# Reordered start-up of the mamba + MoE kernel: split input-weight load, finer DMA semaphores, and a new order of the first loads, splits and projections on every engine

A Trainium2 kernel in raw Bass, reviewed for correctness before it was run.

## The reference

~~~python
import numpy as np
import jax
import jax.numpy as jnp
def _softmax(x, axis=-1):
    return jax.nn.softmax(x, axis=axis)
def _gelu(x):
    return jax.nn.gelu(x, approximate=True)
def _silu(x):
    return jax.nn.silu(x)
def _sigmoid(x):
    return jax.nn.sigmoid(x)
def _layernorm(x, axis=-1, eps=1e-05):
    m = jnp.mean(x, axis=axis, keepdims=True)
    v = jnp.var(x, axis=axis, keepdims=True)
    return (x - m) / jnp.sqrt(v + eps)
def _scatter_add(tgt, idx, src, axis=0):
    return tgt.at[idx].add(src)
def _segment_sum(src, seg, n):
    return jax.ops.segment_sum(src, seg, n)
kernel_name = 'mk_seq_postln_d1_jaxref_r4_9dc92a'
def setup_inputs(seed: int=0):
    np.random.seed(seed)
    _w = jnp.asarray
    def _L0_attn_setup():
        import jax, jax.numpy as jnp
        import numpy as np
        D_MODEL = 256
        D_STATE = 64
        EXPAND = 2
        D_INNER = D_MODEL * EXPAND
        DT_RANK = 32
        B, L = (4, 1024)
        key = jax.random.key(seed)
        ks = jax.random.split(key, 8)
        s = lambda fan_in: 1.0 / np.sqrt(fan_in)
        return {'x': jax.random.normal(ks[0], (B, L, D_MODEL), dtype=jnp.float32), 'W_in': jax.random.uniform(ks[1], (2 * D_INNER, D_MODEL), minval=-s(D_MODEL), maxval=s(D_MODEL)), 'conv_w': jax.random.uniform(ks[2], (D_INNER, 1, 4), minval=-s(4), maxval=s(4)), 'conv_b': jax.random.uniform(ks[3], (D_INNER,), minval=-s(4), maxval=s(4)), 'W_x': jax.random.uniform(ks[4], (DT_RANK + 2 * D_STATE, D_INNER), minval=-s(D_INNER), maxval=s(D_INNER)), 'W_dt': jax.random.uniform(ks[5], (D_INNER, DT_RANK), minval=-s(DT_RANK), maxval=s(DT_RANK)), 'b_dt': jax.random.uniform(ks[6], (D_INNER,), minval=-s(DT_RANK), maxval=s(DT_RANK)), 'W_out': jax.random.uniform(ks[7], (D_MODEL, D_INNER), minval=-s(D_INNER), maxval=s(D_INNER))}
    _L0_attn_in = _L0_attn_setup()
    def _L0_ffn_setup():
        import jax, jax.numpy as jnp
        import numpy as np
        E = 16
        K = 4
        NG = 4
        TG = 2
        SCALE = 2.5
        NORM_TOPK = True
        H = 256
        I = 128
        SH_I = I * 2
        B, S = (2, 512)
        key = jax.random.key(seed)
        ks = jax.random.split(key, 9)
        def w(k, shape, fan_in):
            return jax.random.normal(k, shape, jnp.float32) * (1.0 / np.sqrt(fan_in))
        return {'hidden_states': jax.random.normal(ks[0], (B, S, H), jnp.float32), 'gate_w': w(ks[1], (E, H), H), 'gate_bias': jnp.zeros((E,), jnp.float32), 'Wg': w(ks[2], (E, I, H), H), 'Wu': w(ks[3], (E, I, H), H), 'Wd': w(ks[4], (E, H, I), I), 'Ws_g': w(ks[5], (SH_I, H), H), 'Ws_u': w(ks[6], (SH_I, H), H), 'Ws_d': w(ks[7], (H, SH_I), SH_I)}
    _L0_ffn_in = _L0_ffn_setup()
    _d = {'L0_attn_x': _L0_attn_in['x'], 'L0_attn_W_in': _L0_attn_in['W_in'], 'L0_attn_conv_w': _L0_attn_in['conv_w'], 'L0_attn_conv_b': _L0_attn_in['conv_b'], 'L0_attn_W_x': _L0_attn_in['W_x'], 'L0_attn_W_dt': _L0_attn_in['W_dt'], 'L0_attn_b_dt': _L0_attn_in['b_dt'], 'L0_attn_W_out': _L0_attn_in['W_out'], 'L0_ffn_gate_w': _L0_ffn_in['gate_w'], 'L0_ffn_gate_bias': _L0_ffn_in['gate_bias'], 'L0_ffn_Wg': _L0_ffn_in['Wg'], 'L0_ffn_Wu': _L0_ffn_in['Wu'], 'L0_ffn_Wd': _L0_ffn_in['Wd'], 'L0_ffn_Ws_g': _L0_ffn_in['Ws_g'], 'L0_ffn_Ws_u': _L0_ffn_in['Ws_u'], 'L0_ffn_Ws_d': _L0_ffn_in['Ws_d']}
    _x0 = _d['L0_attn_x']
    _d['L0_attn_x'] = jax.random.normal(jax.random.fold_in(jax.random.key(seed), 1), (2, 2048, 256), dtype=_x0.dtype)
    del _x0
    return _d
def reference(L0_attn_x, L0_attn_W_in, L0_attn_conv_w, L0_attn_conv_b, L0_attn_W_x, L0_attn_W_dt, L0_attn_b_dt, L0_attn_W_out, L0_ffn_gate_w, L0_ffn_gate_bias, L0_ffn_Wg, L0_ffn_Wu, L0_ffn_Wd, L0_ffn_Ws_g, L0_ffn_Ws_u, L0_ffn_Ws_d):
    def _L0_attn_ref(x, W_in, conv_w, conv_b, W_x, W_dt, b_dt, W_out):
        import jax, jax.numpy as jnp
        import numpy as np
        D_MODEL = 256
        D_STATE = 64
        EXPAND = 2
        D_INNER = D_MODEL * EXPAND
        DT_RANK = 32
        B, L = (4, 1024)
        Bsz, Lseq, _ = x.shape
        d_inner = W_in.shape[0] // 2
        shortcut = x
        xz = jnp.einsum('bld,ed->ble', x, W_in)
        xs, z = (xz[..., :d_inner], xz[..., d_inner:])
        xc = jax.lax.conv_general_dilated(xs.transpose(0, 2, 1), conv_w, (1,), [(3, 0)], dimension_numbers=('NCH', 'OIH', 'NCH'), feature_group_count=d_inner)
        xc = jax.nn.silu(xc + conv_b[None, :, None]).transpose(0, 2, 1)
        xp = jnp.einsum('ble,fe->blf', xc, W_x)
        dt = xp[..., :DT_RANK]
        a = jax.nn.softplus(jnp.einsum('blr,er->ble', dt, W_dt) + b_dt)
        y = xc * a
        out = jnp.einsum('ble,de->bld', y * jax.nn.silu(z), W_out)
        return out + shortcut
    def _L0_ffn_ref(hidden_states, gate_w, gate_bias, Wg, Wu, Wd, Ws_g, Ws_u, Ws_d):
        import jax, jax.numpy as jnp
        import numpy as np
        E = 16
        K = 4
        NG = 4
        TG = 2
        SCALE = 2.5
        NORM_TOPK = True
        H = 256
        I = 128
        SH_I = I * 2
        B, S = (2, 512)
        x = hidden_states
        b, s, h = x.shape
        n = b * s
        xf = x.reshape(n, h)
        logits = xf @ gate_w.T
        scores = jax.nn.sigmoid(logits)
        sfc = scores + gate_bias
        epg = E // NG
        grp = sfc.reshape(n, NG, epg)
        g_scores = jax.lax.top_k(grp, 2)[0].sum(-1)
        _, gidx = jax.lax.top_k(g_scores, TG)
        gmask = jax.nn.one_hot(gidx, NG, dtype=sfc.dtype).sum(1)
        emask = jnp.repeat(gmask, epg, axis=1)
        masked = jnp.where(emask > 0, sfc, -jnp.inf)
        _, topk_idx = jax.lax.top_k(masked, K)
        topk_w = jnp.take_along_axis(scores, topk_idx, axis=1)
        if K > 1 and NORM_TOPK:
            topk_w = topk_w / (topk_w.sum(-1, keepdims=True) + 1e-20)
        topk_w = topk_w * SCALE
        cw = (jax.nn.one_hot(topk_idx, E, dtype=topk_w.dtype) * topk_w[..., None]).sum(1)
        hg = jnp.einsum('nh,eih->nei', xf, Wg)
        hu = jnp.einsum('nh,eih->nei', xf, Wu)
        act = jax.nn.silu(hg) * hu
        y = jnp.einsum('nei,ne,ehi->nh', act, cw, Wd)
        shared = jax.nn.silu(xf @ Ws_g.T) * (xf @ Ws_u.T) @ Ws_d.T
        y = y + shared
        return (x + y.reshape(b, s, h)).astype(hidden_states.dtype)
    x = L0_attn_x
    x = _layernorm(x + _L0_attn_ref(x, L0_attn_W_in, L0_attn_conv_w, L0_attn_conv_b, L0_attn_W_x, L0_attn_W_dt, L0_attn_b_dt, L0_attn_W_out), axis=-1)
    x = _layernorm(x + _L0_ffn_ref(x, L0_ffn_gate_w, L0_ffn_gate_bias, L0_ffn_Wg, L0_ffn_Wu, L0_ffn_Wd, L0_ffn_Ws_g, L0_ffn_Ws_u, L0_ffn_Ws_d), axis=-1)
    return x
_drawn_inputs = setup_inputs
def setup_inputs(seed=0):
    import zlib
    import numpy as np
    out = dict(_drawn_inputs(seed))
    spreads = {'L0_ffn_gate_bias': (0.0, 0.1)}
    factors = {'L0_attn_W_x': 6.592, 'L0_attn_W_dt': 6.322, 'L0_attn_b_dt': 5.03}
    for name, (base, spread) in spreads.items():
        noise = np.random.default_rng([zlib.crc32(name.encode()), seed]).standard_normal(out[name].shape)
        drawn = base * np.exp(spread * noise) if base else spread * noise
        out[name] = jnp.asarray(drawn.astype(out[name].dtype))
    for name, factor in factors.items():
        out[name] = (out[name] * factor).astype(out[name].dtype)
    return out
~~~

## The kernel before

This version passed the check below.

Parts that the change does not touch are left out, as marked.

~~~python
import concourse.bass as bass
from concourse import mybir
from contextlib import ExitStack
P = 128
F32 = mybir.dt.float32
F32R = mybir.dt.float32r
BF16 = mybir.dt.bfloat16
I32 = mybir.dt.int32
ALU = mybir.AluOpType
ACT = mybir.ActivationFunctionType
AX_X = mybir.AxisListType.X
EPS = 1e-5
SCALE = 2.5
TOP = 4
GROUPS_KEPT = 2
CAP_STEP = 2e38
RSQRT_MAGIC = float(0x5F3759DF)
NEWTON = 3
EXP_MAX = 2.0 ** 60
def mamba_moe(nc, x_tok, x_T, w_in_T, conv_w, conv_b, w_x_T, w_dt_T, b_dt, w_out_T,
              gate_w_T, gate_bias, wg_T, wu_T, wd_T, ws_g_T, ws_u_T, ws_d_T, out, seq_len):
    N, D = x_tok.shape
    DI = w_in_T.shape[1] // 2
    R = w_dt_T.shape[0]
    TAPS = conv_w.shape[2]
    E, _, I = wg_T.shape
    SH = ws_d_T.shape[0]
    T = 512
    NT = N // T
    SUB = T // P
    KD, KI, KS = D // P, DI // P, SH // P
    NG = 4
    EG = E // NG
    ROW = D + 2 * E
    HALVES = 2
    HT = NT // HALVES
    CAP = N + P
    IDLE = E * CAP
    RING = 4
    EARLY = (HT * T * TOP - E * (P - 1)) // P // (SUB * RING) * SUB * RING
    NTILES = -(-(N * TOP + E * (P - 1)) // P // (SUB * RING)) * SUB * RING
    FIRST_DONE = -(-(HT * T * TOP + E * (P - 1)) // P // (SUB * RING)) * SUB * RING
    MOST_DONE = -(-((NT - 1) * T * TOP + E * (P - 1)) // P // (SUB * RING)) * SUB * RING
    LISTED = (EARLY, NTILES - EARLY)
    CLASSES = 3
    HALO = TAPS - 1
    x_buf = nc.dram_tensor("x_buf", (IDLE + P, ROW), F32).ap()
    y_buf = nc.dram_tensor("y_buf", (TOP * N, D), F32).ap()
    gu_hi_buf = nc.dram_tensor("gu_hi_buf", (P, E * KD * 2 * I), F32).ap()
    d_hi_buf = nc.dram_tensor("d_hi_buf", (P, E * D), F32).ap()
    with ExitStack() as ctx:
        def sb(name, shape, dt=F32, scope=ctx):
            return scope.enter_context(nc.sbuf_tensor(name, shape, dt))
        def sem(name):
            return ctx.enter_context(nc.semaphore(name))
        psum = ctx.enter_context(nc.psum_tensor("psum", [P, 8, T], F32))
# ... lines 57 to 61 left out
        LEAD = 1
# ... lines 63 to 72 left out
        NSEG = CLASSES * E
# ... lines 74 to 79 left out
        NORMED = 16
# ... lines 81 to 90 left out
        KDT = 3 * R + 2
        WCOLS = 1024
# ... lines 93 to 145 left out
        ROWS = len(row)
# ... lines 147 to 154 left out
        IDS = 2 * RING
# ... lines 156 to 165 left out
        p3 = ctx.enter_context(ExitStack())
        LATE_IN = SUB * HT // 2
        y_in += [sb(f"y_in{SUB + i}", [P, TOP, D], F32, p3) for i in range(LATE_IN)]
        sb("between", [P, E * D + RING * SUB * ROW], F32, p3)
        y_in += [sb(f"y_in{SUB + i}", [P, TOP, D], F32, p3) for i in range(LATE_IN, 2 * LATE_IN)]
        assert LATE_IN * TOP * D <= E * KD * 2 * I
        win_f = sp[:, :, :].rearrange("p a b -> p (a b)").rearrange("p (k n) -> p k n", k=KD)
        wsgu_f = sh[:, :, :]
        wdt_f = sg[0:KDT, 0, :]
        names = """w_in_in w_x_in w_dt_in w_out_in gate_in w_sgu_in w_sd_in consts_in
            win_h win_l wdt_h wdt_l wdt_step gw_h gw_l wsgu_h wsgu_l
            ones_ready keep_one keep_ready pre_zero id_zero id_ready tri_one tri_ready before_one before_ready const_ready
            xT_in xtok_in x_hi_done x_lo_done x_mm z_mm x_evac z_evac halo_in halo_step halo_done conv_step halo_added
            xc_done m_done
            wx_mm dt_hi dt_lo dt_ones wdt_mm abs_done exp_done ln_done sp_done y_done
            wout_mm ln_in bn bn_mv norm_step norm_ready x1_done xt_mm x1T_h x1T_l
            gate_mm gate_sum gate_exp route_step sel_done rank_mm routed sent0 sent1 sent2
            sgu_mm ssilu h_done sd_mm res_done
            raw_in table_step table_mm table_done pad_at_done pad_ready pads_out w_high w_low w_stored gu_hi_in d_hi_in
            tile_in0 tile_in1 tile_in2 tile_in3 t_mm t_h t_l gu_mm g_silu e_mul at_mm a_h a_l y_mm
            y_evac y_id_done y_sent0_0 y_sent1_0 y_sent2_0 y_sent3_0 y_sent0_1 y_sent1_1
            y_in0 y_in1 y_in2 y_in3 y_in4 y_in5 y_in6 y_in7 y_in8 y_in9 y_in10 y_in11 y_in12 y_in13 y_in14 y_in15
            y_in16 y_in17 y_in18 y_in19 y_paired y_total
            y_used0 y_used1 y_used2 y_used3 y_paired_dve y_summed
            o_bn o_agg o_norm o_ready o_done o_done_dve stored""".split()
        s = {n: sem(n) for n in names}
        def at_least_alone(eng, name, n):
            if isinstance(n, int):
# ... lines 194 to 201 left out
        TABLE_STEPS = (10, 27)
# ... lines 203 to 205 left out
        NORM_STEPS = 4 + 3 * NEWTON
        NQ = NTILES // SUB
# ... lines 208 to 215 left out
        EQS, BQ = EARLY // SUB, MOST_DONE // SUB
        HQ, HB = FIRST_DONE // SUB, FIRST_DONE // SUB // RING
        NB = NTILES // SUB // RING
        HG = HT
# ... lines 220 to 225 left out
        LAG = 4
# ... lines 227 to 229 left out
        BESIDE = SUB * HG
        LATE_BLOCKS = range(SUB * HG, SUB * 2 * HG)
        MOST_BLOCKS, LAST_BLOCKS = LATE_BLOCKS[:SUB * (HG - 1)], LATE_BLOCKS[SUB * (HG - 1):]
        DIRECT = MOST_BLOCKS[0:2]
        PAIRED = [*MOST_BLOCKS[2:], *LAST_BLOCKS]
        NORMS = ((0, BESIDE), (SUB * HG, SUB * (HG + 2)), (SUB * (HG + 2), SUB * 2 * HG))
        assert max(b - a for a, b in NORMS) <= NORMED
        ACT_NORMED = SUB * (2 * HG - 1)
        def out_slot(j, u):
            return u % RING if half_of(j, u) == 0 else u % 2
        def y_left(eng, j, u):
            q, slot, turn, par = quad(j, u)
            if isinstance(q, int) and q < 0:
                return
            if half_of(j, u) == 0:
                at_least(eng, f"y_sent{slot}_0", 16 * SUB * (turn + 1))
            else:
                at_least(eng, f"y_sent{par}_1", 16 * SUB * (RING // 2 * (turn - HB) + slot // 2 + 1))
        def out_free(eng, j, u):
            y_left(eng, j, u - (RING if half_of(j, u) == 0 or half_of(j, u - 2) == 0 else 2))
        def results_sent(eng, h, end):
            for b in range((RING, 2)[h]):
                at_least(eng, f"y_sent{b}_{h}", 16 * SUB * (end // RING if h == 0 else (end - HQ) // 2))
        def late_slot(b):
            return SUB + b - SUB * HG
        def sum_of(g, i):
            return psum[:, 2 * (g - HG) + i // 2, (i % 2) * D:(i % 2 + 1) * D]
        GU_COLS, D_COLS = KD * 2 * I, D
        GU_PIECES, PIECES = E * GU_COLS // WCOLS, (E * GU_COLS + E * D_COLS) // WCOLS
        def piece(i, gu, d):
            if i < GU_PIECES:
                n = WCOLS // GU_COLS
                return gu[:, i * n:(i + 1) * n, :, :].rearrange("p e k i -> p (e k i)")
            n, i = WCOLS // D_COLS, i - GU_PIECES
            return d[:, i * n:(i + 1) * n, :].rearrange("p e d -> p (e d)")
        PIECES_OF = [(0, 1, 2, 3), (4, 5, 6, 7), (8,), (9,), (10,), (11,)] + [()] * (NT - 6)
        assert sum(map(len, PIECES_OF)) == PIECES
        def up_bank(q):
            return 0 if q <= DEEP or (q - DEEP) % 2 == 0 else 2
        def x_turned(q, k):
            if q >= DEEP + 2:
                return psum[:, 5, :]
            return psum[:, 2 if k == 0 else 1 if q == 0 else 5, :]
        TABLE_TILE = HT + 1
        GU_FREE, D_FREE = (5, 13), 6
        LATE_GATE, LATE_RANKS, LATE_SENDS, LATE_TABLE = 0, 3, 3, 6
        DEEP = 5
        PADS_AT = (9, 10, 11, 11)
        HALO_STEPS = 5
        PAIRS = KI // 2
        def x_bank(c):
            return c % 2
        DT_BANK = 2
        def z_bank(c):
            return 2 + c % 2
        block = ctx.enter_context(nc.Block())
        taps = cw_taps
        @block.sync
        def _(sp_):
            sp_.dma_start(win_f, w_in_T.rearrange("(k p) n -> p k n", p=P)).then_inc(s["w_in_in"], 16)
            def load_x(t):
                at_least(sp_, "x_hi_done", t)
                at_least(sp_, "x_lo_done", t)
                sp_.dma_start(xT[:, :, :], x_T.rearrange("(k p) n -> p k n", p=P)[:, :, bass.ds(t * T, T)]) \
                   .then_inc(s["xT_in"], 16)
            def load_tok(t):
                at_least(sp_, "x1_done", SUB * t)
                sp_.dma_start(xtok[:, :, :], x_tok.rearrange("(n p) d -> p n d", p=P)[:, bass.ds(t * SUB, SUB), :]) \
                   .then_inc(s["xtok_in"], 16)
            load_x(0)
            sp_.dma_start(cw_taps[:, :, :], conv_w).then_inc(s["consts_in"], 16)
            sp_.dma_start(cbias[:, :], conv_b).then_inc(s["consts_in"], 16)
            sp_.dma_start(gbias[:, :], gate_bias.to_broadcast([P, E])).then_inc(s["consts_in"], 16)
            for i in range(3):
                sp_.dma_start(wx[:, :, i * R:(i + 1) * R],
                              w_x_T.rearrange("(k p) n -> p k n", p=P)[:, :, 0:R]).then_inc(s["w_x_in"], 16)
                sp_.dma_start(wdt_f[i * R:(i + 1) * R, :], w_dt_T).then_inc(s["w_dt_in"], 16)
            with nc.allow_non_contiguous_dma(reason="one row of 512 biases, once"):
                for i in range(2):
                    sp_.dma_start(wdt_f[3 * R + i:3 * R + i + 1, :].rearrange("o (c p) -> o c p", p=P),
                                  b_dt.rearrange("p c -> c p").unsqueeze(0)).then_inc(s["w_dt_in"], 16)
            sp_.dma_start(wout[:, :, :], w_out_T.rearrange("(k p) n -> p k n", p=P)).then_inc(s["w_out_in"], 16)
            load_tok(0)
            sp_.dma_start(gw[:, :, :], gate_w_T.rearrange("(k p) n -> p k n", p=P)).then_inc(s["gate_in"], 16)
            for i, w in enumerate((ws_g_T, ws_u_T)):
                sp_.dma_start(wsgu_f[:, :, i * SH:(i + 1) * SH],
                              w.rearrange("(k p) n -> p k n", p=P)).then_inc(s["w_sgu_in"], 16)
            sp_.dma_start(wsd[:, :, :], ws_d_T.rearrange("(k p) n -> p k n", p=P)).then_inc(s["w_sd_in"], 16)
            load_x(1)
            for e in range(E):
                for i, w in enumerate((wg_T, wu_T)):
                    sp_.dma_start(raw_gu[:, e, :, i * I:(i + 1) * I],
                                  w[e, :, :].rearrange("(k p) i -> p k i", p=P)).then_inc(s["raw_in"], 16)
                sp_.dma_start(raw_d[:, e, :], wd_T[e, :, :]).then_inc(s["raw_in"], 16)
            def keep_high(i):
                at_least(sp_, "w_high", i + 1)
                if i < GU_PIECES:
                    to = gu_hi_buf[:, i * WCOLS:(i + 1) * WCOLS]
                else:
                    to = d_hi_buf[:, (i - GU_PIECES) * WCOLS:(i - GU_PIECES + 1) * WCOLS]
                sp_.dma_start(to, w_hi_now[:, :].bitcast(F32)).then_inc(s["w_stored"], 16)
            def pads(g):
                for first in table_values(sp_, pad_at, g, IDLE):
                    sp_.dma_start(x_buf[bass.ds(first, P), :], pad_row[:, :]).then_inc(s["pads_out"], 16)
            EQ = E // SUB
            def rows_sent(tiles):
                for i in range(ROWS):
                    at_least(sp_, f"sent{i}", 16 * SUB * TOP * len(range(i, tiles, ROWS)))
            load_x(2)
            for t in range(NT - 1):
                for i in PIECES_OF[t][:2]:
                    keep_high(i)
                load_tok(t + 1)
                for i in PIECES_OF[t][2:3]:
                    keep_high(i)
                if t + 3 < NT:
                    load_x(t + 3)
                for i in PIECES_OF[t][3:]:
                    keep_high(i)
                if t == 0:
                    at_least(sp_, "pad_ready", 1)
                    sp_.dma_start(x_buf[IDLE:IDLE + P, :], pad_row[:, :]).then_inc(s["pads_out"], 16)
            at_least(sp_, "table_done", 2)
            at_least(sp_, "x_mm", KI * NT)
            at_least(sp_, "z_mm", KI * NT)
            rows_sent(HT)
            def load_gu(first, end):
                sp_.dma_start(ew_gu_hi[:, first:end, :, :].rearrange("p e k i -> p (e k i)").bitcast(F32),
                              gu_hi_buf[:, first * GU_COLS:end * GU_COLS]).then_inc(s["gu_hi_in"], 16)
            def load_d(first, end):
                sp_.dma_start(ew_d_hi[:, first:end, :].rearrange("p e d -> p (e d)").bitcast(F32),
                              d_hi_buf[:, first * D_COLS:end * D_COLS]).then_inc(s["d_hi_in"], 16)
            def load_weights_up():
                at_least(sp_, "w_stored", 16 * PIECES)
# ... lines 364 to 420 left out
        def _(pool):
            nc.gpsimd.memset(ident[:, :], 0.0).then_inc(s["id_zero"], 1)
            pool.wait_ge(s["id_zero"], 1)
            nc.gpsimd.affine_select(out=ident[:, :], in_=ident[:, :], compare_op=ALU.not_equal, fill=1.0,
                                    base=0, pattern=[[-1, P]], channel_multiplier=1).then_inc(s["id_ready"], 1)
            nc.gpsimd.memset(tri[:, :], 1.0).then_inc(s["tri_one"], 1)
            pool.wait_ge(s["tri_one"], 1)
            nc.gpsimd.affine_select(out=tri[:, :], in_=tri[:, :], compare_op=ALU.is_gt, fill=0.0,
                                    base=0, pattern=[[1, P]], channel_multiplier=-1).then_inc(s["tri_ready"], 1)
            nc.gpsimd.memset(ones[:, :], 1.0).then_inc(s["ones_ready"], 1)
            nc.gpsimd.memset(before[:, :, :], 1.0).then_inc(s["before_one"], 1)
            pool.wait_ge(s["before_one"], 1)
            nc.gpsimd.affine_select(out=before[:, :, :], in_=before[:, :, :], compare_op=ALU.is_gt, fill=0.0,
                                    base=0, pattern=[[1, NG], [-1, NG]], channel_multiplier=0) \
# ... lines 435 to 441 left out
            nc.gpsimd.memset(pad_row[:, 0:D + E], 0.0)
            nc.gpsimd.memset(pad_row[:, D + E:ROW], float(TOP * N)).then_inc(s["pad_ready"], 1)
            def halo(t):
                n = HALO_STEPS * t
                at_least(pool, "halo_in", KI * t)
                at_least(pool, "halo_added", PAIRS * t)
                nc.gpsimd.tensor_tensor(halo_kept[:, :, :], halo_x[:, :, :],
                                        keep[:, bass.ds(t, 1)].unsqueeze(2).to_broadcast([P, KI, HALO]),
                                        ALU.mult).then_inc(s["halo_step"], 1)
                at_least(pool, "halo_step", n + 1)
                for h, k in ((halo_3, 0), (halo_2, 1), (halo_1, 2)):
                    nc.gpsimd.tensor_tensor(h[:, :, :], halo_kept[:, :, k:HALO],
                                            taps[:, :, k:k + 1].to_broadcast([P, KI, HALO - k]), ALU.mult) \
                             .then_inc(s["halo_step"], 1)
                at_least(pool, "halo_step", n + 3)
                nc.gpsimd.tensor_tensor(halo_3[:, :, 0:2], halo_3[:, :, 0:2], halo_2[:, :, :], ALU.add) \
                         .then_inc(s["halo_step"], 1)
                at_least(pool, "halo_step", n + HALO_STEPS)
                nc.gpsimd.tensor_tensor(halo_3[:, :, 0:1], halo_3[:, :, 0:1], halo_1[:, :, :], ALU.add) \
                         .then_inc(s["halo_done"], 1)
            def gate_product(t, chunks):
                at_least(pool, "wout_mm", 2 * t)
                for c in chunks:
                    at_least(pool, "xc_done", KI * t + c + 1)
                    at_least(pool, "z_evac", KI * t + c + 1)
                    nc.gpsimd.tensor_tensor(m[:, c, :], xc[:, c, :], zs[:, c, :], ALU.mult).then_inc(s["m_done"], 1)
            def send(t, blocks=range(SUB)):
                at_least_alone(pool, "routed", t + 1)
                at_least_alone(pool, "x1_done", SUB * (t + 1))
                for b in blocks:
                    for k in range(TOP):
                        nc.gpsimd.indirect_dma_start(
                            out=x_buf, out_offset=bass.IndirectOffsetOnAxis(ap=row_id[t % ROWS][:, b, k:k + 1], axis=0),
                            in_=row[t % ROWS][:, b, :], in_offset=None).then_inc(s[f"sent{t % ROWS}"], 16)
            pool.wait_ge(s["keep_one"], 2)
            pool.wait_ge(s["keep_ready"], N // seq_len)
            pool.wait_ge(s["consts_in"], 48)
            halo(0)
            gate_product(0, range(KI))
            halo(1)
            def tile(t, sends=True, first=False, halos=True, last=False):
                if sends:
                    send(t - 2, range(0, 1))
                if not first:
                    gate_product(t, range(2, KI))
                if sends:
                    send(t - 2, range(1, SUB))
                if not last:
                    at_least(pool, "norm_ready", t + 1)
                    gate_product(t + 1, range(0, 2))
                if halos:
# ... lines 493 to 496 left out
            def send_results(j, u):
# ... lines 498 to 500 left out
                y_sent = y_out[out_slot(j, u)]
                at_least_alone(pool, "y_evac", q + 1)
                at_least_alone(pool, "y_id_done", 2 * SUB * (q + 1))
                for i in range(SUB):
                    nc.gpsimd.indirect_dma_start(
# ... lines 506 to 514 left out
        def _(pe):
# ... lines 516 to 520 left out
            def x_proj(t, c):
# ... lines 522 to 526 left out
                project(psum[:, x_bank(c), :], t, c).then_inc(s["x_mm"], 1)
            def z_proj(t, c):
                if c == 0:
                    at_least(pe, "dt_lo", t)
# ... lines 531 to 603 left out
            def shared_down(t):
                at_least(pe, "h_done", KS * (t + 1))
                for b in range(SUB):
# ... lines 607 to 609 left out
                    if b % 2:
                        mm.then_inc(s["sd_mm"], 1)
            def table_mm(h):
                at_least(pe, "table_step", sum(TABLE_STEPS[:h + 1]))
                if h == 0:
                    at_least(pe, "gate_sum", TABLE_TILE + 1)
                    at_least(pe, "routed", TABLE_TILE)
                for i, v in enumerate((tile_ef, tile_row)):
                    mm = pe.matmul(table_bank(h, i), v[:, :], ident[:, 0:LISTED[h]], start=True, stop=True)
                mm.then_inc(s["table_mm"], 1)
            def tile(t, first=False):
                dt_out(t, range(0, 2))
                x_proj(t + 1, 0)
                x_proj(t + 1, 1)
                if t == TABLE_TILE + 1:
                    table_mm(0)
                if not first:
                    shared_up(t - 1, 0)
                dt_out(t, range(2, KI))
                z_proj(t + 1, 0)
                z_proj(t + 1, 1)
                x_proj(t + 1, 2)
                out_proj(t)
                x_proj(t + 1, 3)
                z_proj(t + 1, 2)
                if not first:
                    shared_up(t - 1, 1)
                z_proj(t + 1, 3)
                transposes(t)
                if not first:
                    shared_down(t - 1)
                dt_in(t + 1)
                gate(t)
                if not first:
                    ranks(t - 1)
            pe.wait_ge(s["win_h"], 1)
            pe.wait_ge(s["win_l"], 1)
            for c in range(2):
                x_proj(0, c)
            for c in range(2):
                z_proj(0, c)
            for c in range(2, KI):
                x_proj(0, c)
                z_proj(0, c)
            pe.wait_ge(s["w_x_in"], 48)
            dt_in(0)
            pe.wait_ge(s["wdt_h"], 1)
            pe.wait_ge(s["wdt_l"], 1)
            pe.wait_ge(s["dt_ones"], 1)
            pe.wait_ge(s["w_out_in"], 16)
            pe.wait_ge(s["id_ready"], 1)
            pe.wait_ge(s["gw_h"], 1)
# ... lines 662 to 665 left out
            pe.wait_ge(s["wsgu_h"], 1)
            pe.wait_ge(s["wsgu_l"], 1)
            pe.wait_ge(s["w_sd_in"], 16)
            for t in range(1, NT - 1):
                tile(t)
# ... lines 671 to 788 left out
        def _(act):
            A = nc.scalar.activation
            def split_x(t):
                at_least(act, "xT_in", 16 * (t + 1))
                at_least(act, "x_mm", KI * t)
                at_least(act, "z_mm", KI * t)
                A(x_hi[:, :, :], xT[:, :, :], ACT.Copy).then_inc(s["x_hi_done"], 1)
            def conv_in(t, chunks):
                for c in chunks:
# ... lines 798 to 801 left out
                    A(xc[:, c, :], psum[:, x_bank(c), :], ACT.Identity, bias=cbias[:, c:c + 1],
                      scale=taps[:, c, HALO:HALO + 1]).then_inc(s["x_evac"], 1)
                    A(halo_x[:, c, :], psum[:, x_bank(c), T - HALO:T], ACT.Copy).then_inc(s["halo_in"], 1)
            def silu_z(t, chunks):
                for c in chunks:
                    at_least(act, "z_mm", KI * t + c + 1)
                    at_least(act, "m_done", KI * (t - 1) + c + 1)
                    A(zs[:, c, :], psum[:, z_bank(c), :], ACT.Silu).then_inc(s["z_evac"], 1)
            def silu_xc(t, chunks):
                for c in chunks:
                    at_least(act, "halo_added", PAIRS * t + c // 2 + 1)
                    A(xc[:, c, :], xc[:, c, :], ACT.Silu).then_inc(s["xc_done"], 1)
            def dt_high(t):
                at_least(act, "wx_mm", t + 1)
                at_least(act, "wdt_mm", KI * t)
                A(dt[0:3 * R, :], psum[0:3 * R, DT_BANK, :], ACT.Copy).then_inc(s["dt_hi"], 1)
            def abs_part(t, chunks):
                for c in chunks:
# ... lines 820 to 829 left out
            def normalize(t):
# ... lines 831 to 833 left out
                for b in range(SUB):
                    A(row[t % ROWS][:, b, 0:D], xtok[:, b, :], ACT.Identity, bias=shift[:, b:b + 1],
                      scale=rstd[:, b:b + 1]).then_inc(s["x1_done"], 1)
            def x1T_high(t):
                at_least(act, "sgu_mm", KS * t)
                at_least(act, "gate_mm", t)
                for k in range(KD):
                    at_least(act, "xt_mm", KD * t + k + 1)
                    A(x1T_hi[:, k, :], psum[:, 4 + k, :], ACT.Copy).then_inc(s["x1T_h"], 1)
            def gate_exp(t):
                at_least(act, "gate_sum", t + 1)
                A(score[:, :, :], score[:, :, :], ACT.Exp, scale=-1.0).then_inc(s["gate_exp"], 1)
            def shared_silu(t, i):
                at_least(act, "sgu_mm", KS * t + i + 1)
                A(sg[:, i, :], psum[:, 6, :], ACT.Silu).then_inc(s["ssilu"], 1)
            def weights_high(i):
                at_least(act, "raw_in", 16 * 3 * E)
                at_least(act, "w_stored", 16 * i)
                at_least(act, "w_low", i)
                A(w_hi_now[:, :], piece(i, raw_gu, raw_d), ACT.Copy).then_inc(s["w_high"], 1)
            def tile(t, first=False, more=True):
                abs_part(t, range(0, 2))
                if not first:
                    gate_exp(t - 1)
                log_part(t, range(0, 2))
                conv_in(t + 1, range(0, 2))
# ... lines 860 to 863 left out
                silu_z(t + 1, range(0, 2))
                if not first:
                    shared_silu(t - 1, 0)
                conv_in(t + 1, range(2, 3))
                silu_xc(t + 1, range(0, 2))
                conv_in(t + 1, range(3, KI))
                silu_z(t + 1, range(2, 3))
                for i in PIECES_OF[t][1:2] if t < 2 else PIECES_OF[t]:
                    weights_high(i)
                normalize(t)
                if not first:
                    shared_silu(t - 1, 1)
                silu_z(t + 1, range(3, KI))
                silu_xc(t + 1, range(2, KI))
                for i in PIECES_OF[t][2:3]:
                    weights_high(i)
                x1T_high(t)
                if more:
                    split_x(t + 2)
                dt_high(t + 1)
                for i in PIECES_OF[t][3:]:
                    weights_high(i)
                nc.scalar.preload_act_table_set("natural_log_exp_and_others")
            act.wait_ge(s["w_in_in"], 16)
            A(win_hi[:, :, :], win_f, ACT.Copy).then_inc(s["win_h"], 1)
            split_x(0)
            act.wait_ge(s["consts_in"], 48)
            conv_in(0, range(0, 2))
            silu_z(0, range(0, 2))
            for c in range(2, KI):
                conv_in(0, range(c, c + 1))
                silu_z(0, range(c, c + 1))
            split_x(1)
            silu_xc(0, range(KI))
            act.wait_ge(s["w_dt_in"], 80)
            A(wdt[:, :], wdt_f, ACT.Copy).then_inc(s["wdt_h"], 1)
            dt_high(0)
            act.wait_ge(s["gate_in"], 16)
            A(gw_hi, gw[:, :, :], ACT.Copy).then_inc(s["gw_h"], 1)
            act.wait_ge(s["w_sgu_in"], 32)
            A(wsgu_hi[:, :, :], wsgu_f, ACT.Copy).then_inc(s["wsgu_h"], 1)
            act.wait_ge(s["win_l"], 1)
            act.wait_ge(s["wdt_l"], 1)
            act.wait_ge(s["wsgu_l"], 1)
            nc.scalar.preload_act_table_set("natural_log_exp_and_others")
            for t in range(NT - 1):
                tile(t, t == 0, t < NT - 2)
            def x_high(j, u, k):
                q, slot, turn, par = quad(j, u)
                at_least(act, "t_mm", KD * q + k + 1)
                at_least(act, "gu_mm", q - 1)
                A(t_hi[par][:, k, :], x_turned(q, k), ACT.Copy).then_inc(s["t_h"], 1)
            def gate_silu(j, u):
                q, slot, turn, par = quad(j, u)
# ... lines 918 to 921 left out
            def act_high(j, u):
                q, slot, turn, par = quad(j, u)
                at_least(act, "at_mm", q + 1)
                at_least(act, "y_mm", q)
                A(a_hi[:, :], psum[:, 4, :], ACT.Copy).then_inc(s["a_h"], 1)
            def result(j, u):
                q, slot, turn, par = quad(j, u)
# ... lines 929 to 931 left out
                for i in range(SUB):
                    ins = A(y_out[out_slot(j, u)][:, i, :], psum[:, 6 + i // 2, (i % 2) * D:(i % 2 + 1) * D], ACT.Copy,
                            scale=y_w[:, q % IDS, i:i + 1])
                ins.then_inc(s["y_evac"], 1)
# ... lines 936 to 1012 left out
        def _(dve):
            V = nc.vector
# ... lines 1015 to 1051 left out
            def softplus(t, i):
# ... lines 1053 to 1058 left out
                V.tensor_tensor(m[:, c, :], m[:, c, :], sp[:, c, :], ALU.mult).then_inc(s["y_done"], 1)
            def x_low(t):
                at_least(dve, "x_hi_done", t + 1)
                at_least(dve, "x_mm", KI * t)
# ... lines 1063 to 1065 left out
            def weights_low(i):
                at_least(dve, "w_high", i + 1)
                V.tensor_tensor(piece(i, ew_gu_lo, ew_d_lo), piece(i, raw_gu, raw_d), f32(w_hi_now[:, :]), ALU.subtract) \
                 .then_inc(s["w_low"], 1)
            def norm_in(t, halves):
                at_least(dve, "xtok_in", 16 * (t + 1))
# ... lines 1072 to 1108 left out
            STEPS = 39
# ... lines 1110 to 1176 left out
            def place(t):
# ... lines 1178 to 1185 left out
                for b in range(SUB):
                    step(V.max(pos8[:, b, :], posn[:, b, :]), t, b == SUB - 1)
                V.tensor_scalar(row_id[t % ROWS][:, :, :], pos8[:, :, 0:TOP], 1.0, None, ALU.subtract).then_inc(s["routed"], 1)
                assert done[0] == STEPS, done[0]
            table_n = [0]
            def then(ins):
                table_n[0] += 1
                ins.then_inc(s["table_step"], 1)
                dve.wait_ge(s["table_step"], table_n[0])
            tile_bits = P.bit_length() - 1
            def ones_row(n):
# ... lines 1197 to 1209 left out
            def second_sizes():
                V.tensor_copy(pad_at[:, :], counts[0:1, NT, :]).then_inc(s["pad_at_done"], 1)
                at_least(dve, "table_mm", 1)
                at_least(dve, "sent0", 16 * SUB * TOP * len(range(0, NT, ROWS)))
# ... lines 1214 to 1248 left out
            def table_out(h):
                at_least(dve, "table_mm", h + 1)
                for i, v in enumerate((tile_e, tile_at)):
                    first = sum(LISTED[:h])
                    V.tensor_copy(v[:, first:first + LISTED[h]], table_bank(h, i)).then_inc(s["table_done"], 1)
            def tile(t, first=False, more=True):
                if not first:
# ... lines 1256 to 1267 left out
                if t < 2:
                    weights_low(PIECES_OF[t][0])
                if not first:
                    shared_act(t - 1, 0)
                conv(t + 1, 2)
# ... lines 1273 to 1276 left out
                if t < 2:
                    weights_low(PIECES_OF[t][1])
                if not first:
                    shared_act(t - 1, 1)
                    pick(t - 1)
                x1T_low(t)
                for i in PIECES_OF[t][2:3]:
                    weights_low(i)
                if not first:
                    choose(t - 1)
                if t >= 2:
                    for i in PIECES_OF[t]:
                        weights_low(i)
                if t == TABLE_TILE:
                    first_table()
                dt_low(t + 1)
                if more:
                    x_low(t + 2)
                if not first:
                    residual(t - 1)
                for i in PIECES_OF[t][3:]:
                    weights_low(i)
            dve.wait_ge(s["win_h"], 1)
            V.tensor_tensor(win_lo[:, :, :], win_f, f32(win_hi[:, :, :]), ALU.subtract).then_inc(s["win_l"], 1)
            V.memset(keep[:, :], 1.0).then_inc(s["keep_one"], 1)
            V.memset(halo_x[:, :, :], 0.0).then_inc(s["keep_one"], 1)
            V.memset(dt[3 * R:KDT, :].bitcast(F32), 1.0).then_inc(s["dt_ones"], 1)
            dve.wait_ge(s["keep_one"], 2)
            for t in range(0, NT, seq_len // T):
                V.memset(keep[:, t:t + 1], 0.0).then_inc(s["keep_ready"], 1)
            V.memset(ones_f[:, :, :], 1.0).then_inc(s["pre_zero"], 1)
            V.memset(block_start[:, :, 1:E], 1.0).then_inc(s["pre_zero"], 1)
            V.memset(block_start[:, :, 0:1], 0.0).then_inc(s["pre_zero"], 1)
            x_low(0)
            dve.wait_ge(s["consts_in"], 48)
            for c in range(KI):
                conv(0, c)
                if c % 2:
                    conv_halo(0, c // 2)
            x_low(1)
            dve.wait_ge(s["wdt_h"], 1)
            dve.wait_ge(s["id_ready"], 1)
            low, bias = slice(2 * R, 3 * R), slice(3 * R, KDT)
            V.tensor_tensor(wdt_f[bias, :], wdt_f[bias, :], f32(wdt[bias, :]), ALU.subtract).then_inc(s["wdt_step"], 1)
            V.tensor_scalar(wdt[bias, :], f32(wdt[bias, :]), ident[bias, 3 * R:3 * R + 1], None, ALU.mult) \
             .then_inc(s["wdt_step"], 1)
            dve.wait_ge(s["wdt_step"], 2)
            V.scalar_tensor_tensor(wdt[bias, :], wdt_f[bias, :], ident[bias, 3 * R + 1:3 * R + 2], f32(wdt[bias, :]),
                                   ALU.mult, ALU.add).then_inc(s["wdt_step"], 1)
            dve.wait_ge(s["wdt_step"], 3)
            V.tensor_tensor(wdt[low, :], wdt_f[low, :], f32(wdt[low, :]), ALU.subtract).then_inc(s["wdt_l"], 1)
            dt_low(0)
            dve.wait_ge(s["gw_h"], 1)
            V.tensor_tensor(gw_lo, gw[:, :, :], f32(gw_hi), ALU.subtract).then_inc(s["gw_l"], 1)
            dve.wait_ge(s["wsgu_h"], 1)
            V.tensor_tensor(wsgu_lo[:, :, :], wsgu_f, f32(wsgu_hi[:, :, :]), ALU.subtract).then_inc(s["wsgu_l"], 1)
            dve.wait_ge(s["before_ready"], 1)
            dve.wait_ge(s["const_ready"], 3)
            dve.wait_ge(s["pre_zero"], 3)
            for t in range(NT - 1):
                tile(t, t == 0, t < NT - 2)
            def turned_low(j, u, k):
                q, slot, turn, par = quad(j, u)
                at_least(dve, "t_h", KD * q + k + 1)
                V.tensor_tensor(t_lo[par][:, k, :], x_turned(q, k), f32(t_hi[par][:, k, :]), ALU.subtract) \
                 .then_inc(s["t_l"], 1)
            def weigh(j, u):
                q, slot, turn, par = quad(j, u)
# ... lines 1345 to 1348 left out
            def act_low(j, u):
                q, slot, turn, par = quad(j, u)
                at_least(dve, "a_h", q + 1)
                V.tensor_tensor(a_lo[:, :], psum[:, 4, :], f32(a_hi[:, :]), ALU.subtract).then_inc(s["a_l"], 1)
            def block_sum(g, i, u, n):
                x2 = res[:, bass.ds(SUB * g + i, 1), :].squeeze(1)
# ... lines 1355 to 1473 left out
_ORDER = ("x_tok x_T w_in_T conv_w conv_b w_x_T w_dt_T b_dt w_out_T gate_w_T gate_bias "
          "wg_T wu_T wd_T ws_g_T ws_u_T ws_d_T").split()
def kernel(L0_attn_x, L0_attn_W_in, L0_attn_conv_w, L0_attn_conv_b, L0_attn_W_x, L0_attn_W_dt, L0_attn_b_dt,
# ... lines 1477 to 1506 left out
    for name in _ORDER:
        a = np.ascontiguousarray(laid[name])
        arrays[f"in_{name}"] = a
        args.append(nc.dram_tensor(f"in_{name}", a.shape, mb.dt.from_np(a.dtype), kind="ExternalInput").ap())
    out = nc.dram_tensor("out_dram", x.shape, mb.dt.from_np(x.dtype), kind="ExternalOutput").ap()
# ... lines 1512 to 1515 left out
~~~

## The change

The change shortens the time before the first matmuls and removes stalls in the first tile. `w_in` arrives in an x half and a z half, so the x projections start once their half is split into high and low parts. The bias rows move to the ACT queue, the expert weights get two semaphores so that early pieces need not wait for late loads, and `wd_T` comes in four larger DMAs. The work on `wdt` moves ahead of the second `x` split, an activation table is preloaded, and the first tile's `z_proj(1, 0)` fills a slot that the shared expert does not use yet.

~~~diff
--- before.py
+++ after.py
@@ -171,18 +171,18 @@
         assert LATE_IN * TOP * D <= E * KD * 2 * I
         win_f = sp[:, :, :].rearrange("p a b -> p (a b)").rearrange("p (k n) -> p k n", k=KD)
         wsgu_f = sh[:, :, :]
         wdt_f = sg[0:KDT, 0, :]
-        names = """w_in_in w_x_in w_dt_in w_out_in gate_in w_sgu_in w_sd_in consts_in
+        names = """w_in_x_in w_in_z_in w_x_in w_dt_in w_out_in gate_in w_sgu_in w_sd_in consts_in bias_in
             win_h win_l wdt_h wdt_l wdt_step gw_h gw_l wsgu_h wsgu_l
             ones_ready keep_one keep_ready pre_zero id_zero id_ready tri_one tri_ready before_one before_ready const_ready
             xT_in xtok_in x_hi_done x_lo_done x_mm z_mm x_evac z_evac halo_in halo_step halo_done conv_step halo_added
             xc_done m_done
             wx_mm dt_hi dt_lo dt_ones wdt_mm abs_done exp_done ln_done sp_done y_done
             wout_mm ln_in bn bn_mv norm_step norm_ready x1_done xt_mm x1T_h x1T_l
             gate_mm gate_sum gate_exp route_step sel_done rank_mm routed sent0 sent1 sent2
             sgu_mm ssilu h_done sd_mm res_done
-            raw_in table_step table_mm table_done pad_at_done pad_ready pads_out w_high w_low w_stored gu_hi_in d_hi_in
+            raw_in0 raw_in1 table_step table_mm table_done pad_at_done pad_ready pads_out w_high w_low w_stored gu_hi_in d_hi_in
             tile_in0 tile_in1 tile_in2 tile_in3 t_mm t_h t_l gu_mm g_silu e_mul at_mm a_h a_l y_mm
             y_evac y_id_done y_sent0_0 y_sent1_0 y_sent2_0 y_sent3_0 y_sent0_1 y_sent1_1
             y_in0 y_in1 y_in2 y_in3 y_in4 y_in5 y_in6 y_in7 y_in8 y_in9 y_in10 y_in11 y_in12 y_in13 y_in14 y_in15
             y_in16 y_in17 y_in18 y_in19 y_paired y_total
@@ -261,8 +261,9 @@
                 n = WCOLS // GU_COLS
                 return gu[:, i * n:(i + 1) * n, :, :].rearrange("p e k i -> p (e k i)")
             n, i = WCOLS // D_COLS, i - GU_PIECES
             return d[:, i * n:(i + 1) * n, :].rearrange("p e d -> p (e d)")
+        RAW_FIRST = E // 2
         PIECES_OF = [(0, 1, 2, 3), (4, 5, 6, 7), (8,), (9,), (10,), (11,)] + [()] * (NT - 6)
         assert sum(map(len, PIECES_OF)) == PIECES
         def up_bank(q):
             return 0 if q <= DEEP or (q - DEEP) % 2 == 0 else 2
@@ -285,9 +286,8 @@
         block = ctx.enter_context(nc.Block())
         taps = cw_taps
         @block.sync
         def _(sp_):
-            sp_.dma_start(win_f, w_in_T.rearrange("(k p) n -> p k n", p=P)).then_inc(s["w_in_in"], 16)
             def load_x(t):
                 at_least(sp_, "x_hi_done", t)
                 at_least(sp_, "x_lo_done", t)
                 sp_.dma_start(xT[:, :, :], x_T.rearrange("(k p) n -> p k n", p=P)[:, :, bass.ds(t * T, T)]) \
@@ -296,32 +296,35 @@
                 at_least(sp_, "x1_done", SUB * t)
                 sp_.dma_start(xtok[:, :, :], x_tok.rearrange("(n p) d -> p n d", p=P)[:, bass.ds(t * SUB, SUB), :]) \
                    .then_inc(s["xtok_in"], 16)
             load_x(0)
+            win_from = w_in_T.rearrange("(k p) n -> p k n", p=P)
+            sp_.dma_start(win_f[:, :, 0:DI], win_from[:, :, 0:DI]).then_inc(s["w_in_x_in"], 16)
+            sp_.dma_start(win_f[:, :, DI:2 * DI], win_from[:, :, DI:2 * DI]).then_inc(s["w_in_z_in"], 16)
             sp_.dma_start(cw_taps[:, :, :], conv_w).then_inc(s["consts_in"], 16)
             sp_.dma_start(cbias[:, :], conv_b).then_inc(s["consts_in"], 16)
-            sp_.dma_start(gbias[:, :], gate_bias.to_broadcast([P, E])).then_inc(s["consts_in"], 16)
+            for i in range(3):
+                sp_.dma_start(wdt_f[i * R:(i + 1) * R, :], w_dt_T).then_inc(s["w_dt_in"], 16)
             for i in range(3):
                 sp_.dma_start(wx[:, :, i * R:(i + 1) * R],
                               w_x_T.rearrange("(k p) n -> p k n", p=P)[:, :, 0:R]).then_inc(s["w_x_in"], 16)
-                sp_.dma_start(wdt_f[i * R:(i + 1) * R, :], w_dt_T).then_inc(s["w_dt_in"], 16)
-            with nc.allow_non_contiguous_dma(reason="one row of 512 biases, once"):
-                for i in range(2):
-                    sp_.dma_start(wdt_f[3 * R + i:3 * R + i + 1, :].rearrange("o (c p) -> o c p", p=P),
-                                  b_dt.rearrange("p c -> c p").unsqueeze(0)).then_inc(s["w_dt_in"], 16)
-            sp_.dma_start(wout[:, :, :], w_out_T.rearrange("(k p) n -> p k n", p=P)).then_inc(s["w_out_in"], 16)
-            load_tok(0)
+            load_x(1)
             sp_.dma_start(gw[:, :, :], gate_w_T.rearrange("(k p) n -> p k n", p=P)).then_inc(s["gate_in"], 16)
             for i, w in enumerate((ws_g_T, ws_u_T)):
                 sp_.dma_start(wsgu_f[:, :, i * SH:(i + 1) * SH],
                               w.rearrange("(k p) n -> p k n", p=P)).then_inc(s["w_sgu_in"], 16)
+            sp_.dma_start(wout[:, :, :], w_out_T.rearrange("(k p) n -> p k n", p=P)).then_inc(s["w_out_in"], 16)
+            load_tok(0)
+            sp_.dma_start(gbias[:, :], gate_bias.to_broadcast([P, E])).then_inc(s["bias_in"], 16)
             sp_.dma_start(wsd[:, :, :], ws_d_T.rearrange("(k p) n -> p k n", p=P)).then_inc(s["w_sd_in"], 16)
-            load_x(1)
             for e in range(E):
                 for i, w in enumerate((wg_T, wu_T)):
                     sp_.dma_start(raw_gu[:, e, :, i * I:(i + 1) * I],
-                                  w[e, :, :].rearrange("(k p) i -> p k i", p=P)).then_inc(s["raw_in"], 16)
-                sp_.dma_start(raw_d[:, e, :], wd_T[e, :, :]).then_inc(s["raw_in"], 16)
+                                  w[e, :, :].rearrange("(k p) i -> p k i", p=P)) \
+                       .then_inc(s["raw_in0" if e < RAW_FIRST else "raw_in1"], 16)
+            for e in range(0, E, SUB):
+                sp_.dma_start(raw_d[:, e:e + SUB, :], wd_T[e:e + SUB, :, :].rearrange("e p d -> p e d")) \
+                   .then_inc(s["raw_in1"], 16)
             def keep_high(i):
                 at_least(sp_, "w_high", i + 1)
                 if i < GU_PIECES:
                     to = gu_hi_buf[:, i * WCOLS:(i + 1) * WCOLS]
@@ -474,10 +477,11 @@
                             out=x_buf, out_offset=bass.IndirectOffsetOnAxis(ap=row_id[t % ROWS][:, b, k:k + 1], axis=0),
                             in_=row[t % ROWS][:, b, :], in_offset=None).then_inc(s[f"sent{t % ROWS}"], 16)
             pool.wait_ge(s["keep_one"], 2)
             pool.wait_ge(s["keep_ready"], N // seq_len)
-            pool.wait_ge(s["consts_in"], 48)
+            pool.wait_ge(s["consts_in"], 32)
             halo(0)
+            pool.wait_ge(s["wdt_l"], 1)
             gate_product(0, range(KI))
             halo(1)
             def tile(t, sends=True, first=False, halos=True, last=False):
                 if sends:
@@ -622,12 +626,15 @@
                 x_proj(t + 1, 0)
                 x_proj(t + 1, 1)
                 if t == TABLE_TILE + 1:
                     table_mm(0)
-                if not first:
+                if first:
+                    z_proj(t + 1, 0)
+                else:
                     shared_up(t - 1, 0)
                 dt_out(t, range(2, KI))
-                z_proj(t + 1, 0)
+                if not first:
+                    z_proj(t + 1, 0)
                 z_proj(t + 1, 1)
                 x_proj(t + 1, 2)
                 out_proj(t)
                 x_proj(t + 1, 3)
@@ -645,8 +652,10 @@
             pe.wait_ge(s["win_h"], 1)
             pe.wait_ge(s["win_l"], 1)
             for c in range(2):
                 x_proj(0, c)
+            pe.wait_ge(s["win_h"], 2)
+            pe.wait_ge(s["win_l"], 2)
             for c in range(2):
                 z_proj(0, c)
             for c in range(2, KI):
                 x_proj(0, c)
@@ -846,9 +855,12 @@
             def shared_silu(t, i):
                 at_least(act, "sgu_mm", KS * t + i + 1)
                 A(sg[:, i, :], psum[:, 6, :], ACT.Silu).then_inc(s["ssilu"], 1)
             def weights_high(i):
-                at_least(act, "raw_in", 16 * 3 * E)
+                if i < RAW_FIRST * GU_COLS // WCOLS:
+                    at_least(act, "raw_in0", 16 * 2 * RAW_FIRST)
+                else:
+                    at_least(act, "raw_in1", 16 * (2 * (E - RAW_FIRST) + E // SUB))
                 at_least(act, "w_stored", 16 * i)
                 at_least(act, "w_low", i)
                 A(w_hi_now[:, :], piece(i, raw_gu, raw_d), ACT.Copy).then_inc(s["w_high"], 1)
             def tile(t, first=False, more=True):
@@ -883,29 +895,35 @@
                 dt_high(t + 1)
                 for i in PIECES_OF[t][3:]:
                     weights_high(i)
                 nc.scalar.preload_act_table_set("natural_log_exp_and_others")
-            act.wait_ge(s["w_in_in"], 16)
-            A(win_hi[:, :, :], win_f, ACT.Copy).then_inc(s["win_h"], 1)
+            with nc.allow_non_contiguous_dma(reason="one row of 512 biases, once"):
+                for i in range(2):
+                    act.dma_start(wdt_f[3 * R + i:3 * R + i + 1, :].rearrange("o (c p) -> o c p", p=P),
+                                  b_dt.rearrange("p c -> c p").unsqueeze(0)).then_inc(s["w_dt_in"], 16)
+            nc.scalar.preload_act_table_set("silu_and_others")
             split_x(0)
-            act.wait_ge(s["consts_in"], 48)
+            act.wait_ge(s["w_in_x_in"], 16)
+            A(win_hi[:, :, 0:DI], win_f[:, :, 0:DI], ACT.Copy).then_inc(s["win_h"], 1)
+            act.wait_ge(s["w_in_z_in"], 16)
+            A(win_hi[:, :, DI:2 * DI], win_f[:, :, DI:2 * DI], ACT.Copy).then_inc(s["win_h"], 1)
+            act.wait_ge(s["consts_in"], 32)
             conv_in(0, range(0, 2))
+            act.wait_ge(s["w_dt_in"], 80)
+            A(wdt[:, :], wdt_f, ACT.Copy).then_inc(s["wdt_h"], 1)
             silu_z(0, range(0, 2))
             for c in range(2, KI):
                 conv_in(0, range(c, c + 1))
                 silu_z(0, range(c, c + 1))
+            silu_xc(0, range(KI))
             split_x(1)
-            silu_xc(0, range(KI))
-            act.wait_ge(s["w_dt_in"], 80)
-            A(wdt[:, :], wdt_f, ACT.Copy).then_inc(s["wdt_h"], 1)
             dt_high(0)
             act.wait_ge(s["gate_in"], 16)
             A(gw_hi, gw[:, :, :], ACT.Copy).then_inc(s["gw_h"], 1)
             act.wait_ge(s["w_sgu_in"], 32)
             A(wsgu_hi[:, :, :], wsgu_f, ACT.Copy).then_inc(s["wsgu_h"], 1)
-            act.wait_ge(s["win_l"], 1)
+            act.wait_ge(s["win_l"], 2)
             act.wait_ge(s["wdt_l"], 1)
-            act.wait_ge(s["wsgu_l"], 1)
             nc.scalar.preload_act_table_set("natural_log_exp_and_others")
             for t in range(NT - 1):
                 tile(t, t == 0, t < NT - 2)
             def x_high(j, u, k):
@@ -1295,10 +1313,8 @@
                 if not first:
                     residual(t - 1)
                 for i in PIECES_OF[t][3:]:
                     weights_low(i)
-            dve.wait_ge(s["win_h"], 1)
-            V.tensor_tensor(win_lo[:, :, :], win_f, f32(win_hi[:, :, :]), ALU.subtract).then_inc(s["win_l"], 1)
             V.memset(keep[:, :], 1.0).then_inc(s["keep_one"], 1)
             V.memset(halo_x[:, :, :], 0.0).then_inc(s["keep_one"], 1)
             V.memset(dt[3 * R:KDT, :].bitcast(F32), 1.0).then_inc(s["dt_ones"], 1)
             dve.wait_ge(s["keep_one"], 2)
@@ -1307,14 +1323,18 @@
             V.memset(ones_f[:, :, :], 1.0).then_inc(s["pre_zero"], 1)
             V.memset(block_start[:, :, 1:E], 1.0).then_inc(s["pre_zero"], 1)
             V.memset(block_start[:, :, 0:1], 0.0).then_inc(s["pre_zero"], 1)
             x_low(0)
-            dve.wait_ge(s["consts_in"], 48)
+            for i in range(2):
+                part = slice(i * DI, (i + 1) * DI)
+                dve.wait_ge(s["win_h"], i + 1)
+                V.tensor_tensor(win_lo[:, :, part], win_f[:, :, part], f32(win_hi[:, :, part]), ALU.subtract) \
+                 .then_inc(s["win_l"], 1)
+            dve.wait_ge(s["consts_in"], 32)
             for c in range(KI):
                 conv(0, c)
                 if c % 2:
                     conv_halo(0, c // 2)
-            x_low(1)
             dve.wait_ge(s["wdt_h"], 1)
             dve.wait_ge(s["id_ready"], 1)
             low, bias = slice(2 * R, 3 * R), slice(3 * R, KDT)
             V.tensor_tensor(wdt_f[bias, :], wdt_f[bias, :], f32(wdt[bias, :]), ALU.subtract).then_inc(s["wdt_step"], 1)
@@ -1324,15 +1344,17 @@
             V.scalar_tensor_tensor(wdt[bias, :], wdt_f[bias, :], ident[bias, 3 * R + 1:3 * R + 2], f32(wdt[bias, :]),
                                    ALU.mult, ALU.add).then_inc(s["wdt_step"], 1)
             dve.wait_ge(s["wdt_step"], 3)
             V.tensor_tensor(wdt[low, :], wdt_f[low, :], f32(wdt[low, :]), ALU.subtract).then_inc(s["wdt_l"], 1)
+            x_low(1)
             dt_low(0)
             dve.wait_ge(s["gw_h"], 1)
             V.tensor_tensor(gw_lo, gw[:, :, :], f32(gw_hi), ALU.subtract).then_inc(s["gw_l"], 1)
             dve.wait_ge(s["wsgu_h"], 1)
             V.tensor_tensor(wsgu_lo[:, :, :], wsgu_f, f32(wsgu_hi[:, :, :]), ALU.subtract).then_inc(s["wsgu_l"], 1)
             dve.wait_ge(s["before_ready"], 1)
             dve.wait_ge(s["const_ready"], 3)
+            dve.wait_ge(s["bias_in"], 16)
             dve.wait_ge(s["pre_zero"], 3)
             for t in range(NT - 1):
                 tile(t, t == 0, t < NT - 2)
             def turned_low(j, u, k):
~~~

## The check

The check is the build for the chip, then a run in the instruction-level simulator with its race detector on. The run must end, and the outputs must be finite and agree with the reference within bounds. The ways it can end:

A. it passes
B. a data race: two accesses to the same memory (SBUF, PSUM or DRAM) that nothing orders, a PSUM bank conflict among them
C. a semaphore race: a wait that different increments can meet, or an increment or clear that is not ordered with a wait and can change what the wait sees
D. deadlock or hang: instructions wait on each other for ever, whether the build finds the cycle, the simulator stops, or the run times out
E. NaN or inf turns up in an output or on the way
F. wrong values: finite, but they differ from the reference by more than the check allows
G. a read of memory that was never written or still holds another tile's data, or an access out of bounds
H. the build refuses the kernel: no space, an operand or instruction that the hardware rules do not allow, or a check of the builder such as low-precision accumulation
I. the chip stops the program with an error

## The review, before the run

Sizes used: D=256, DI=512, E=16, SUB=4, KD=2, KI=4, GU_COLS=512, WCOLS=1024.

**Counts of increments against waits.**
- `consts_in` keeps two DMAs (`cw_taps`, `cbias`). Pool, ACT and DVE all wait for 32, the full count.
- `gbias` moves to `bias_in`. DVE waits for 16 before its tile loop, and routing there is the visible kind of work that would use it.
- `w_dt_in` gets three DMAs from SP and two from ACT. The only wait is for 80, so no subset of the increments can meet it, although two queues share the semaphore.
- `raw_in0` gets 2·8 DMAs = 256, and the wait is `16 * 2 * RAW_FIRST` = 256.
- `raw_in1` gets 16 gate/up DMAs plus 4 `raw_d` DMAs = 320. The wait is 16·(16+4) = 320.
- The piece boundary is 8·512/1024 = 4. Pieces 0–3 hold exactly experts 0–7, and pieces 4–11 wait on `raw_in1`. DVE's `weights_low` follows `w_high`, so it inherits the right wait.
- `win_h` and `win_l` rise to 2, each from one engine in order. PE waits for 1 before `x_proj(0, 0..1)` and for 2 before any `z_proj`. ACT waits for `win_l` 2 before its tile loop, where `sp` (which holds `win_f`) may be written.

**Overlapping accesses.** The two `win_f` halves interleave by `k` but share no bytes. ACT writes the z half of `win_hi` while PE and DVE read the x half, also disjoint. Unordered interleaved DMA writes already passed in `raw_gu` and `wx`.

**The dropped `act.wait_ge(s["wsgu_l"], 1)`.** `wsgu_f` is `sh`. DVE reads it for `wsgu_lo`, and `h_done` points to DVE as the later writer. ACT's visible shared-expert write is `sg`, guarded by the retained `wdt_l` wait. `shared_silu` waits for `sgu_mm`, and PE waits for `wsgu_l` before issuing that work. A hidden ACT write to `sh` in tile 0, ahead of any ACT wait that covers DVE's `wsgu_lo` work, would be a race, but the pairing of `sg` and `sh` argues against one.

**Deadlock walk.**
- SP blocks first at `load_x(1)`, on `x_hi_done` 1 and `x_lo_done` 1. ACT's `split_x(0)` needs only `load_x(0)`, which is issued first. DVE reaches `x_low(0)` after memsets alone.
- The `wdt` copy on ACT needs DMAs issued before `load_x(1)` and its own two. Nothing circular there.
- Pool's new wait on `wdt_l` follows `halo(0)`, so `conv_halo(0, ·)` still gets `halo_done`. DVE reaches `wdt_l` through `conv` and `wdt_h`. Neither needs `m_done` nor `halo(1)`.
- `split_x(1)` now follows `silu_xc(0)`, which needs `halo_added` from DVE. DVE's `x_low(1)` comes later still and needs `x_hi_done` 2. `dt_low(0)` then needs `dt_high(0)`, which ACT issues right after `split_x(1)`.

**PSUM.** In the first tile, `z_proj(1, 0)` moves ahead of `dt_out(0, range(2, KI))`. It writes bank 2, which `dt_in(0)` used. `at_least(pe, "dt_lo", t)` with t=1 holds it until that bank has been read. Chunk order, and so `z_mm` counting, is unchanged.

**Layouts.** `wd_T[e:e + SUB]` as `p e d` matches `raw_d[:, e:e + SUB, :]` (128×4×256). The moved bias DMAs keep their APs and the non-contiguous permission. All 98 rows of `wdt_f` are loaded before the copy.

**Other safe points.** `halo_x` is cleared before Pool's `halo(0)` through `keep_one`. `wdt_f` is changed in place only after `wdt_h`. Arithmetic is unchanged.

**Least trust:** the dropped `wsgu_l` wait, since the ACT code of tile 0 is partly out of view. After it come the set name `"silu_and_others"` and any hidden user of a renamed semaphore.

A 90%, B 4%, C 1%, D 2%, E 0.5%, F 0.5%, G 0.5%, H 1.2%, I 0.3%

Forecast: A

## The result

The version passed the check. It also gave the right result on a Trainium2 chip.

## Why

The change reorders the start-up and splits some semaphores. It holds because each moved consumer still waits for its full count, and no moved wait closes a circle.

**Full counts.** `consts_in` now counts two DMAs, and Pool, ACT and DVE each wait for 32. A `consts_in` wait left at 48 would never be met. `gbias` has `bias_in`, for which DVE waits at 16 before its tile loop. That wait orders the late `gbias` load before its use.

`raw_in0` counts 2·8 DMAs, or 256, which equals `16 * 2 * RAW_FIRST`. `raw_in1` counts 16 gate and up DMAs plus 4 of `raw_d`, or 320, which equals `16 * (2 * (E - RAW_FIRST) + E // SUB)`. With one `raw_d` load per expert still assumed, the wait would ask for 512 and hang.

The boundary `i < RAW_FIRST * GU_COLS // WCOLS` is 4. A piece of 1024 columns holds two experts, so pieces 0 to 3 are experts 0 to 7. A boundary one too high would make piece 4, which reads experts 8 and 9, wait for `raw_in0` and not for `raw_in1`. DVE's `weights_low` waits for `w_high`, so it inherits the right load.

**One semaphore, two queues.** `w_dt_in` receives three DMAs from SP and two from ACT. The only visible wait is for 80, the total of all five, so the arrival order does not matter. A wait for a partial count would not say which rows had landed.

**Halves of `w_in`.** ACT raises `win_h` after each half, and DVE waits for `i + 1` before it subtracts. PE waits for 1 on `win_h` and `win_l` before `x_proj(0, 0)`, and for 2 before the first `z_proj`. If PE kept only the waits for 1, nothing shown would order `z_proj(0, 0)` after the write of the z half.

**Pool's new wait.** On Pool, `halo(0)` comes before `pool.wait_ge(s["wdt_l"], 1)`, and `gate_product(0, ...)` after it. On DVE, `conv_halo(0, ...)` comes before the instruction that raises `wdt_l`. If `conv_halo` waits for `halo_done`, as its name suggests, Pool has raised it by then. The path to `wdt_l` needs ACT's `conv_in` and `silu_z` of tile 0. For that tile `silu_z` asks for `m_done` of at most 0, so `silu_z` does not need Pool's products; part of `conv_in` is not shown. Placed before `halo(0)`, the same wait would probably leave Pool and DVE waiting for each other; this was not run.

**The second split of x.** ACT's `split_x(1)` now follows `silu_xc(0, range(KI))`, which needs `halo_added`. DVE's `conv_halo` calls for tile 0, by their name the steps for that count, precede its `x_low(1)`, which needs `x_hi_done` 2. `dt_low(0)` comes after `x_low(1)`, and ACT runs `dt_high(0)` right after `split_x(1)`. The dependencies run one way.

**PSUM bank 2.** In the first PE tile `z_proj(1, 0)` moves ahead of the second half of `dt_out`. It writes bank 2, which is also `DT_BANK`. The line `at_least(pe, "dt_lo", t)` makes it wait for DVE's low part of tile 0.

**Dropped wait.** ACT no longer waits for `wsgu_l`. PE still does, and ACT's visible `sg` writes in `shared_silu` wait for `sgu_mm`. The clean race-detector run supports that no unordered ACT write to `sh` remained.

**Not settled.** The evidence does not show why Pool waits for `wdt_l` before its products, nor whether the kernel would pass without that wait. It does not show the gain in time either. No variant with a wait removed was run.

## On a chip

This version also gave the right result on a Trainium2 chip, so that question is closed for the run shown. In general a simulator pass leaves open how DMA completions from two queues interleave in time; the DMA page of the Trainium skill says that only a semaphore's full count means that all data has landed, and the visible DMA waits this change touches ask for full counts. Other chip timings are not covered by anything shown.

## The review in hindsight

The forecast was right. What decided it was the counting: the waits it listed were matched with their increments (32, 16, 80, 256, 320, and 2 for the halves), and the piece boundary was worked out as 4. The waits of 16 for the two loads of `w_in` were not recounted there; each has one DMA and is right. The deadlock walk then placed Pool's new wait after `halo(0)` and found that nothing on the way to `wdt_l` needs `m_done`. The bank argument was closed with the line `at_least(pe, "dt_lo", t)`.

The place named as least trusted, the dropped `wsgu_l` wait on ACT, proved harmless. The review said openly that the first tile's ACT code was partly out of view, so the doubt was fair. Some steps rest on names, among them that `conv_halo` gets what it needs from `halo_done`, and that it raises `halo_added`. The run bears out that there is no deadlock. The semaphore total of about 150 is correct on a recount of the list.

## What to carry to other kernels

When one DMA semaphore is split, or several loads are merged into fewer, recount every wait on it, and check that the boundary between the new semaphores falls where the consumer's pieces change source. When two queues raise one semaphore with DMAs in flight together, wait only for the total: the DMA page of the Trainium skill says that an intermediate value does not tell which bytes have landed. When a wait is added or moved on one engine, list what that engine has already signalled before it, and walk the other engines up to the awaited increment to see that they need nothing from behind the wait.
